# A change to a kernel

A Trainium2 kernel in Tile for eight cores. Each change is traced through the code before it is run; then its result is given, and at the end why.

## The inputs

From the reference program:

~~~python
kernel_name = 'mk_conv_preact_d1_conv_nhwc768_9e1717'
_drawn_inputs = setup_float32
def setup_float32(seed: int = 0):
    np.random.seed(seed)
    _w = jnp.asarray
    def _rec_inputs():
        import jax
        import jax.numpy as jnp
        _gk = jax.random.key(0)
        x = -0.0001538 + 1 * jax.random.normal(jax.random.fold_in(_gk, 1), (8, 32, 32, 768), jnp.float32)
        return x
    x = _rec_inputs()
    def _L0_conv_setup():
        import jax, jax.numpy as jnp
        import numpy as np
        B, Hs, Ws, DIM = (8, 32, 32, 768)
        NH, HD = (12, 64)
        def get_rel_pos(size, rel_pos):
            coords = jnp.arange(size)[:, None] - jnp.arange(size)[None, :] + (size - 1)
            return rel_pos[coords]
        key = jax.random.key(0)
        ks = jax.random.split(key, 7)
        inv = 1.0 / np.sqrt(DIM)
        return {'x': jax.random.normal(ks[0], (B, Hs, Ws, DIM), jnp.float32), 'qkv_w': jax.random.normal(ks[1], (3 * DIM, DIM), jnp.float32) * inv, 'qkv_b': jax.random.normal(ks[2], (3 * DIM,), jnp.float32) * 0.02, 'proj_w': jax.random.normal(ks[3], (DIM, DIM), jnp.float32) * inv, 'proj_b': jax.random.normal(ks[4], (DIM,), jnp.float32) * 0.02, 'rel_pos_h': jax.random.normal(ks[5], (2 * Hs - 1, HD), jnp.float32) * 0.02, 'rel_pos_w': jax.random.normal(ks[6], (2 * Ws - 1, HD), jnp.float32) * 0.02}
    _L0_conv_all = _L0_conv_setup()
    _L0_conv_in = {k: v for k, v in _L0_conv_all.items() if k in ('qkv_w', 'qkv_b', 'proj_w', 'proj_b', 'rel_pos_h', 'rel_pos_w', )}
    del _L0_conv_all
    return {
        "x": x,
        "L0_conv_qkv_w": _L0_conv_in["qkv_w"],
        "L0_conv_qkv_b": _L0_conv_in["qkv_b"],
        "L0_conv_proj_w": _L0_conv_in["proj_w"],
        "L0_conv_proj_b": _L0_conv_in["proj_b"],
        "L0_conv_rel_pos_h": _L0_conv_in["rel_pos_h"],
        "L0_conv_rel_pos_w": _L0_conv_in["rel_pos_w"],
    }
def setup_float32(seed=0):
    import zlib
    import numpy as np
    out = dict(_drawn_inputs(seed))
    spreads = {}
    factors = {'L0_conv_qkv_b': 2.739,
     'L0_conv_proj_b': 2.841,
     'L0_conv_rel_pos_h': 3.294,
     'L0_conv_rel_pos_w': 2.838}
    for name, (base, spread) in spreads.items():
        noise = np.random.default_rng([zlib.crc32(name.encode()), seed]).standard_normal(out[name].shape)
        drawn = base * np.exp(spread * noise) if base else spread * noise
        out[name] = jnp.asarray(drawn.astype(out[name].dtype))
    for name, factor in factors.items():
        out[name] = (out[name] * factor).astype(out[name].dtype)
    return out
def setup_inputs():
    return {k: jnp.asarray(v).astype(jnp.bfloat16) for k, v in setup_float32(0).items()}
~~~

## The kernel

This version passes the check below.

~~~python
from collections import deque
from concourse import mybir
import concourse.bass as bass
from concourse.libnrt import CoreAddress
from concourse.masks import make_identity
from concourse.replica_groups import get_dma_mask_from_physical, logical_to_physical_core_id
AF = mybir.ActivationFunctionType
ALU = mybir.AluOpType
AX = mybir.AxisListType
bf = mybir.dt.bfloat16
f32 = mybir.dt.float32
PSUM = bass.MemoryType.PSUM
C = 768
L = 1024
NH, HD = 12, 64
NP = NH // 2
NG = NP // 2
KC = C // 128
NT = L // 128
QB = 256
NQB = L // QB
NU = NT // 2
G = 32
CG = C // G
ST = 32
TOP = 79.0
RS_MAX, RS_MIN = 1e32, 1e-34
SCALE = HD ** -0.5
KORD = (0, 2, 1, 3, 4, 5)
def input_shard_spec():
    return {"x": (("core_a", "core_b", "hbm"), None, None, None)}
def kernel(tc, ins, outs):
    nc = tc.nc
    x = ins["x"].rearrange("b h w c -> (b h w) c")
    wqkv = ins["L0_conv_qkv_w"]
    bqkv = ins["L0_conv_qkv_b"]
    wp = ins["L0_conv_proj_w"]
    bp = ins["L0_conv_proj_b"]
    rph = ins["L0_conv_rel_pos_h"]
    rpw = ins["L0_conv_rel_pos_w"]
    of = outs[0].rearrange("b h w c -> b (h w) c")
    with tc.sbuf_pool(name="keep", bufs=1) as kp, tc.tile_pool(name="psum", bufs=1, space=PSUM) as pp, \
         tc.tile_pool(name="dram", bufs=1, space=bass.MemoryType.DRAM) as dp:
        def ps_s(name, shape=(128, 2, 512), dt=f32):
            return pp.tile(list(shape), dt, name=name, tag="s", bufs=2)
        def ps_w(shape, dt, name):
            return pp.tile(shape, dt, name=name, tag="w", bufs=2)
        def ps_o(shape, dt, name):
            return pp.tile(shape, dt, name=name, tag="o", bufs=2)
        xk = [kp.tile([128, C], bf, name=f"xk{t}") for t in range(NT)]
        V = kp.tile([128, NT, NH, HD + 1], bf, name="V")
        WpT = kp.tile([128, KC, C], bf, name="WpT")
        ao = [kp.tile([128, C], bf, name=f"ao{t}") for t in range(NT)]
        nshift = kp.tile([128, NG, 2, NQB], f32, name="nshift")
        rs_all = kp.tile([128, NQB, NP, 4], f32, name="rs_all")
        ident = kp.tile([128, 128], bf, name="ident")
        anyi = kp.tile([1, 1], mybir.dt.int32, name="anyi")
        bp_b = kp.tile([128, C], bf, name="bp_b")
        Qg, Kg, Rg, QO, KO = ([None] * NG for _ in range(5))
        def alloc_group(pool, g):
            Qg[g] = pool.tile([128, 2, L], bf, name=f"Q{g}")
            Kg[g] = pool.tile([128, 2, L], bf, name=f"K{g}")
            QO[g] = pool.tile([128, 2, L], bf, name=f"QO{g}")
            KO[g] = pool.tile([128, 2, L], bf, name=f"KO{g}")
        alloc_group(kp, NG - 1)
        saved = [[dp.tile([128, 2, L], bf, name=f"sv{g}_{i}") for i in range(4)] for g in range(NG - 1)]
        def scores(qb, p, u, t=None):
            g, r = divmod(p, 2)
            w = QB if t is None else 128
            q0 = qb * QB + (0 if t is None else t * 128)
            nk = 512 // w
            ps = ps_s("s")
            sv = ps[:].rearrange("p e (k q) -> p e k q", q=w)
            for k in range(nk):
                ks = slice((nk * u + k) * 128, (nk * u + k + 1) * 128)
                for e, (ka, qa) in enumerate(((Kg[g], Qg[g]), (KO[g], QO[g]))):
                    nc.tensor.matmul(sv[:, e, k], ka[:, r, ks], qa[:, r, q0:q0 + w], start=True, stop=True)
            pt = kp.tile([128, 2, 512], bf, name="P", bufs=12)
            nc.scalar.activation(pt[:], ps[:], AF.Exp, bias=nshift[:, g, r, qb:qb + 1])
            return pt
        class Av:
            def __init__(self, qb, p, units, t=None):
                self.qb, self.p, self.t, self.i, self.po = qb, p, t, 0, None
                self.w = QB if t is None else 128
                self.nk = 512 // self.w
                self.ts = (0, 1) if t is None else (t,)
                self.units = [pt[:].rearrange("p e (k q) -> p e k q", q=self.w) for pt in units]
                self.todo = [(tt, e) for tt in self.ts for e in range(2)]
            def piece(self):
                if self.i == 0:
                    self.po = ps_o([128, 2, 2, HD + 1], f32, "o")
                t, e = self.todo[self.i]
                c0 = t * 128 if self.t is None else 0
                for kt in range(NT):
                    nc.tensor.matmul(self.po[:, t, e, :], self.units[kt // self.nk][:, e, kt % self.nk, c0:c0 + 128],
                                     V[:, kt, 2 * self.p + e, :], start=(kt == 0), stop=(kt == NT - 1))
                self.i += 1
                if self.i < len(self.todo):
                    return False
                t0, t1 = self.ts[0], self.ts[-1] + 1
                rs = rs_all[:, self.qb, self.p, 2 * t0:2 * t1].rearrange("p (t e) -> p t e", e=2)
                nc.vector.reciprocal(rs, self.po[:, t0:t1, :, HD])
                for t in self.ts:
                    dst = ao[2 * self.qb + t][:, 2 * self.p * HD:(2 * self.p + 2) * HD].rearrange("p (e d) -> p e d", d=HD)
                    nc.vector.tensor_tensor(dst, self.po[:, t, :, 0:HD],
                                            rs[:, t - t0].unsqueeze(2).to_broadcast([128, 2, HD]), ALU.mult)
                return True
        unit_no = 0
        avq = deque()
        others = deque()
        state = {"v": False}
        def run_others(limit):
            while others and others[0][0] <= limit:
                others.popleft()[1]()
        def av_pieces(n):
            for _ in range(n):
                if not avq or not state["v"]:
                    return
                if avq[0].piece():
                    a = avq.popleft()
                    if a.p == NP - 1:
                        queue_project([2 * a.qb + t for t in a.ts])
        def step(qb, p, t=None):
            nonlocal unit_no
            while len(avq) > 1:
                assert state["v"]
                av_pieces(1)
            units = []
            for u in range(NU if t is None else NU // 2):
                units.append(scores(qb, p, u, t))
                unit_no += 1
                if t is not None:
                    av_pieces((0, 4 if len(avq) > 1 or len(avq[0].todo) > 2 else 2)[u])
                elif state["v"]:
                    av_pieces((0, 1, 1, 2)[u] if len(avq) < 2 else (1, 2, 2, 3)[u])
                run_others(unit_no)
            avq.append(Av(qb, p, units, t))
        with tc.sbuf_pool(name="ph1", bufs=1) as p1:
            for g in range(NG - 1):
                alloc_group(p1, g)
            OH = p1.tile([64, L], bf, name="OH")
            xT = p1.tile([128, KC, L], bf, name="xT")
            WV = p1.tile([128, KC, C], bf, name="WV")
            WQ, WK = [None] * NG, [None] * NG
            bqk = p1.tile([128, 12], f32, name="bqk")
            bv_b = p1.tile([128, C], bf, name="bv_b")
            b12 = p1.tile([12, 128], bf, name="b12")
            rt = p1.tile([63, 2, 2, HD], bf, name="rt")
            for t in range(NT):
                (nc.scalar if t % 2 else nc.sync).dma_start(out=xk[t][:], in_=x[t * 128:(t + 1) * 128, :])
            pin = tc.keep_in_program_order
            def load_t(dst, src):
                for c in range(KC):
                    nc.sync.dma_start(out=dst[:, c, :], in_=src[:, c * 128:(c + 1) * 128], transpose=True)
            def load_qk(g):
                WQ[g] = p1.tile([128, KC, 256], bf, name="WQ", bufs=2)
                load_t(WQ[g], wqkv[g * 256:(g + 1) * 256, :])
                WK[g] = p1.tile([128, KC, 256], bf, name="WK", bufs=2)
                load_t(WK[g], wqkv[C + g * 256:C + (g + 1) * 256, :])
            load_qk(0)
            load_t(WV, wqkv[2 * C:3 * C, :])
            load_qk(1)
            load_t(WpT, wp)
            zero = p1.tile([128, 512], bf, name="zero")
            nc.vector.memset(zero[:], 0.0)
            warm = p1.tile([1, 2], f32, name="warm")
            nc.vector.memset(warm[:], 0.0)
            nc.scalar.activation(warm[:, 1:2], warm[:, 0:1], AF.Sqrt)
            one = p1.tile([128, ST], bf, name="one")
            nc.vector.memset(one[:], 1.0)
            Gt = p1.tile([128, 3 * 128], bf, name="Gt")
            pin(nc.gpsimd.memset(Gt[:], 1.0))
            pin(nc.gpsimd.affine_select(out=Gt[:], in_=Gt[:], pattern=[[1, 3 * 128]], compare_op=ALU.is_ge,
                                        fill=0.0, base=0, channel_multiplier=-CG))
            pin(nc.gpsimd.affine_select(out=Gt[:], in_=Gt[:], pattern=[[-1, 3 * 128]], compare_op=ALU.is_ge,
                                        fill=0.0, base=CG - 1, channel_multiplier=CG))
            Gm = p1.tile([128, 3, 3 * 128], bf, name="Gm")
            make_identity(nc, ident[:])
            half = p1.tile([20, 1], f32, name="half")
            pin(nc.gpsimd.memset(half[:], 0.5))
            pin(nc.gpsimd.dma_start(out=b12[:], in_=bqkv[0:1536].rearrange("(m p) -> m p", p=128)))
            for i, r in enumerate((rph, rpw)):
                for d in range(2):
                    pin(nc.gpsimd.dma_start(out=rt[:, i, d, :], in_=r[:, :]))
            pin(nc.gpsimd.dma_start(out=bv_b[:], in_=bqkv[1536:2304].partition_broadcast(128)))
            pin(nc.gpsimd.dma_start(out=bp_b[:], in_=bp[:].partition_broadcast(128)))
            J = p1.tile([63, 63], bf, name="J")
            pin(nc.gpsimd.memset(J[:], 0.0))
            pin(nc.gpsimd.affine_select(out=J[:], in_=J[:], pattern=[[1, 63]], compare_op=ALU.not_equal,
                                    fill=1.0, base=-62, channel_multiplier=1))
            TB = [p1.tile([128, 32, 4, 32], bf, name=f"TB{i}") for i in range(2)]
            two = p1.tile([128, 2], bf, name="two")
            pin(nc.gpsimd.memset(two[:], 0.0))
            pin(nc.gpsimd.memset(two[0:64, 0:1], 1.0))
            pin(nc.gpsimd.memset(two[64:128, 1:2], 1.0))
            wps = ps_o([128, 512], f32, "wps")
            def keep_clock(n, cols=512):
                for _ in range(n):
                    pin(nc.tensor.matmul(wps[:, 0:cols], zero[:, 0:128], zero[:, 0:cols], start=True, stop=True))
            keep_clock(3)
            gps = [ps_s("gps")[:, 0], ps_s("gps")[:, 0], ps_w([128, 512], f32, "gps")[:]]
            near = ((0, 2), (0, 3), (1, 3))
            for c, (lo, hi) in enumerate(near):
                gp = gps[c][:, lo * 128:hi * 128]
                pin(nc.tensor.matmul(gp, Gt[:, c * 128:(c + 1) * 128], Gt[:, lo * 128:hi * 128], start=True, stop=True))
                pin(nc.vector.tensor_copy(Gm[:, c, lo * 128:hi * 128], gp))
            xs = [ps_s("xs", (128, 2, L), bf) for _ in range(2)]
            xw = [ps_w([128, L], bf, "xw") for _ in range(2)]
            xps = [xs[0][:, 0], xs[0][:, 1], xs[1][:, 0], xs[1][:, 1], xw[0][:], xw[1][:]]
            st = ps_o([128, KC, 2, ST], f32, "st")
            def tr_x(t):
                for c in range(KC):
                    pin(nc.tensor.transpose(xps[c][:, t * 128:(t + 1) * 128], xk[t][:, c * 128:(c + 1) * 128], ident[:]))
            x2s = {}
            def square(t):
                x2 = x2s[t] = p1.tile([128, L], bf, name="sq", bufs=4)
                if t == NT - 1:
                    x2b = x2s[NT] = p1.tile([128, 256], bf, name="sqb")
                    pin(nc.vector.tensor_tensor(x2[:, 0:512], xk[t][:, 0:512], xk[t][:, 0:512], ALU.mult))
                    nc.scalar.activation(x2b[:], xk[t][:, 512:C], AF.Square)
                else:
                    pin(nc.vector.tensor_tensor(x2[:, 0:C], xk[t][:], xk[t][:], ALU.mult))
            def sums(t, i):
                for c in range(KC):
                    if i == 0:
                        src = xk[t][:, c * 128:(c + 1) * 128]
                    elif t == NT - 1 and c > 3:
                        src = x2s[NT][:, (c - 4) * 128:(c - 3) * 128]
                    else:
                        src = x2s[t][:, c * 128:(c + 1) * 128]
                    pin(nc.tensor.matmul(st[:, c, i, :], src, one[:], start=(t == 0 and i == 0 and c == 0),
                                         stop=(t == NT - 1 and i == 1 and c == KC - 1), skip_group_check=True))
            for t in range(NT):
                square(t)
            for f, t in ((0, 0), (2, 0), (0, 1), (2, 1), (1, 0), (1, 1), (0, 2), (1, 2), (0, 3), (2, 2), (1, 3), (0, 4), (2, 3),
                         (1, 4), (0, 5), (1, 5), (0, 6), (2, 4), (1, 6), (0, 7), (1, 7), (2, 5)):
                if f == 2:
                    tr_x(t)
                else:
                    sums(t, f)
            sh = p1.tile([128, 2, KC, 2], bf, name="sh")
            pin(nc.vector.tensor_scalar(sh[:, 0], st[:, :, :, 0], 1.0 / (CG * L), None, ALU.mult))
            pin(nc.vector.scalar_tensor_tensor(sh[:, 1], st[:, :, :, 0], 1.0 / (CG * L), sh[:, 0], ALU.mult, ALU.subtract))
            pcw = ps_o([128, 512], f32, "st")
            pc = pcw[:, 0:12].rearrange("p (c a k) -> p c a k", c=3, a=2)
            pairs = [(c, c2) for c in range(3) for c2 in range(*near[c])]
            for i in range(2):
                shv = sh[:, i].rearrange("p (a c) k -> p c a k", c=3)
                for c, c2 in pairs:
                    pin(nc.tensor.matmul(pc[:, c], Gm[:, c2, c * 128:(c + 1) * 128], shv[:, c2], start=(i == 0 and (c, c2) == pairs[0]),
                                         stop=(i == 1 and (c, c2) == pairs[-1]), skip_group_check=True))
                if i == 0:
                    tr_x(6)
            for t in range(7, NT):
                tr_x(t)
            gs = p1.tile([128, 5, 3, 2], f32, name="gs")
            pin(nc.scalar.activation(gs[:, 1], pc[:, :, :, 0], AF.Square))
            pin(nc.vector.tensor_copy(gs[:, 0], pc[:, :, :, 0]))
            pin(nc.vector.tensor_tensor(gs[:, 2], pc[:, :, :, 1], gs[:, 1], ALU.subtract))
            pin(nc.vector.tensor_scalar(gs[:, 2], gs[:, 2], 0.0, 1e-5, ALU.max, ALU.add))
            pin(nc.scalar.activation(gs[:, 2], gs[:, 2], AF.Sqrt))
            pin(nc.vector.reciprocal(gs[:, 3], gs[:, 2]))
            pin(nc.vector.scalar_tensor_tensor(gs[:, 4], gs[:, 0], -1.0, gs[:, 3], ALU.mult, ALU.mult))
            pb12 = ps_o([128, 12], bf, "pb12")
            pin(nc.tensor.transpose(pb12[:], b12[:], ident[0:12, 0:12]))
            for _ in range(4):
                pin(nc.tensor.matmul(pcw[:, 256:512], zero[:, 0:128], zero[:, 0:256], start=True, stop=True))
            for n in range(2):
                ns = slice(n * 512, (n + 1) * 512)
                for c in KORD:
                    a, b = (gs[:, i, c % 3, c // 3:c // 3 + 1] for i in (3, 4))
                    if c in (2, 3) or (n == 1 and c == 5):
                        pin(nc.scalar.activation(xT[:, c, ns], xps[c][:, ns], AF.Identity, bias=b, scale=a))
                    else:
                        pin(nc.vector.tensor_scalar(xT[:, c, ns], xps[c][:, ns], a, b, ALU.mult, ALU.add))
                    if n == 0 and c == KORD[0]:
                        pin(nc.vector.tensor_copy(bqk[:, 0:6], pb12[:, 0:6]))
                        pin(nc.vector.tensor_scalar(bqk[:, 6:12], pb12[:, 6:12], SCALE, None, ALU.mult))
            for i in range(2):
                pin(nc.gpsimd.memset(TB[i][:].bitcast(mybir.dt.uint32), 0))
            identf = p1.tile([128, 128], f32, name="identf")
            pin(nc.gpsimd.tensor_copy(identf[:], ident[:]))
            ones1 = p1.tile([1, 128], f32, name="ones1")
            pin(nc.gpsimd.memset(ones1[:], 1.0))
            OHv = OH[:].rearrange("p (h w) -> p h w", w=32)
            pin(nc.gpsimd.tensor_copy(OHv[0:32], ident[0:32, 0:32].unsqueeze(2).to_broadcast([32, 32, 32])))
            pin(nc.gpsimd.tensor_copy(OHv[32:64], ident[32:64, 32:64].unsqueeze(1).to_broadcast([32, 32, 32])))
            pin(nc.gpsimd.memset(V[:, :, :, HD:HD + 1], 1.0))
            def table(i):
                tab = p1.tile([128, 64], bf, name="tab", bufs=2)
                pj = ps_o([128, 63], f32, "pj")
                nc.tensor.matmul(pj[:], rt[:, i, :, :].rearrange("j d c -> j (d c)"), J[:], start=True, stop=True)
                nc.vector.tensor_copy(tab[:, 0:63], pj[:])
                for e in range(2):
                    row = tab[64 * e:64 * e + 64, 0:63]
                    win = bass.AP(row.tensor, row.offset, [row.ap[0], [1, 32], [1, 32]])
                    if e:
                        nc.scalar.activation(TB[i][64 * e:64 * e + 64, :, 2 * e + i, :], win, AF.Copy)
                    else:
                        nc.vector.tensor_copy(TB[i][64 * e:64 * e + 64, :, 2 * e + i, :], win)
            nms, sqs = {}, {}
            def qk(g, kind, r, n, ps=None, eng="dve"):
                m = 2 * g + r
                ns = slice(n * 512, (n + 1) * 512)
                W, dst = (WQ[g], Qg[g]) if kind == "q" else (WK[g], Kg[g])
                if ps is None:
                    ps = ps_w([128, 512], f32, "qk")[:]
                for c in KORD:
                    nc.tensor.matmul(ps, W[:, c, r * 128:(r + 1) * 128], xT[:, c, ns], start=(c == KORD[0]), stop=(c == KORD[-1]))
                scale = 1.0 if kind == "q" else SCALE
                bcol = bqk[:, m:m + 1] if kind == "q" else bqk[:, 6 + m:7 + m]
                if eng == "act":
                    nc.scalar.activation(dst[:, r, ns], ps, AF.Identity, bias=bcol, scale=scale)
                else:
                    nc.vector.tensor_scalar(dst[:, r, ns], ps, scale, bcol, ALU.mult, ALU.add)
                if n == 1:
                    sq = p1.tile([128, L], bf, name="sq", bufs=4)
                    nc.vector.tensor_tensor(sq[:], dst[:, r, :], dst[:, r, :], ALU.mult)
                    sqs[g, kind, r] = sq
            def norms(g, rs, kind, r):
                nr, i = len(rs), rs.index(r)
                if (g, rs) not in nms:
                    nms[g, rs] = p1.tile([128, 28], f32, name="nmx", bufs=2)
                nmx = nms[g, rs]
                pn = ps_o([128, NT, 2], f32, "pn")
                sq = sqs.pop((g, kind, r))
                for t in range(NT):
                    nc.tensor.matmul(pn[:, t, :], sq[:, t * 128:(t + 1) * 128], two[:], start=(t == 0), stop=(t == NT - 1),
                                     skip_group_check=True)
                if kind == "q":
                    nc.vector.tensor_reduce(nmx[:, 8 * i:8 * i + 8].rearrange("p (e q) -> p e q", q=NQB),
                                            pn[:].rearrange("p (q t) e -> p e q t", t=2), axis=AX.X, op=ALU.max)
                else:
                    nc.vector.tensor_reduce(nmx[:, 8 * nr + 2 * i:8 * nr + 2 * i + 2], pn[:].rearrange("p t e -> p e t"),
                                            axis=AX.X, op=ALU.max)
            def relh(g, b, eng="dve"):
                if Rg[g] is None:
                    Rg[g] = p1.tile([128, 2, L], bf, name="R")
                Qv = Qg[g][:].rearrange("p r (h w) -> p r h w", w=32)
                Rv = Rg[g][:].rearrange("p r (h w) -> p r h w", w=32)
                ps = ps_w([128, 8, 2, 32], f32, "relh")
                for j in range(8):
                    h = b * 8 + j
                    nc.tensor.matmul(ps[:, j], TB[0][:, 31 - h].rearrange("p g k -> p (g k)"), Qv[:, :, h, :],
                                     start=(j == 0), stop=(j == 7), skip_group_check=True)
                dst = Rv[:, :, b * 8:b * 8 + 8, :].rearrange("p r h w -> p h r w")
                if eng == "act":
                    nc.scalar.activation(dst, ps[:], AF.Copy)
                else:
                    nc.vector.tensor_copy(dst, ps[:])
            def relw(g, b):
                Qv = Qg[g][:].rearrange("p r (h w) -> p r h w", w=32)
                Rv = Rg[g][:].rearrange("p r (h w) -> p r h w", w=32)
                ps = ps_w([128, 8, 2, 32], f32, "relw")
                for j in range(8):
                    w = b * 8 + j
                    nc.tensor.matmul(ps[:, j], TB[1][:, 31 - w].rearrange("p g k -> p (g k)"), Qv[:, :, :, w],
                                     start=(j == 0), stop=(j == 7), skip_group_check=True)
                for r in range(2):
                    dst = Rv[:, r, :, b * 8:b * 8 + 8]
                    nc.vector.tensor_tensor(dst, ps[:, :, r, :].rearrange("p w h -> p h w"), dst, ALU.add)
            def bounds(g, rs):
                nr = len(rs)
                nq, nk, nt = 8 * nr, 10 * nr, 14 * nr
                nmx = nms[g, rs]
                for i, r in enumerate(rs):
                    nc.vector.tensor_reduce(nmx[:, nk + 4 * i:nk + 4 * i + 4], Rg[g][:, r, :].rearrange("p (q t) -> p q t", t=QB),
                                            axis=AX.X, op=ALU.max)
                yield
                pt1 = ps_o([nt, 128], f32, "pt1")
                nc.tensor.transpose(pt1[:], nmx[:, 0:nt], identf[:])
                m1 = p1.tile([nt, 4], f32, name="m1", bufs=2)
                nc.vector.tensor_reduce(m1[:], pt1[:].rearrange("p (a b) -> p a b", b=32), axis=AX.X, op=ALU.max)
                nc.vector.tensor_reduce(m1[0:nk, 0:1], m1[0:nk], axis=AX.X, op=ALU.max)
                nc.gpsimd.tensor_tensor(m1[0:nk, 0:1], m1[0:nk, 0:1], half[0:nk, 0:1], ALU.pow)
                yield
                pt2 = ps_o([1, 4, nt], f32, "pt2")
                for a in range(4):
                    nc.tensor.matmul(pt2[:, a, :], m1[:, a:a + 1], identf[0:nt, 0:nt], start=(a == 0), stop=(a == 3),
                                     skip_group_check=True)
                bd = p1.tile([1, 128], f32, name="bd", bufs=2)
                fl = p1.tile([1, 4, nt], f32, name="fl", bufs=2)
                nc.vector.tensor_copy(fl[:], pt2[:])
                nc.vector.tensor_tensor(bd[:, 32:32 + nq].rearrange("p (m q) -> p m q", q=NQB),
                                        fl[:, 0, 0:nq].rearrange("p (m q) -> p m q", q=NQB),
                                        fl[:, 0, nq:nk].unsqueeze(2).to_broadcast([1, 2 * nr, NQB]), ALU.mult)
                for i in range(nr):
                    flr = fl[:, :, nk + 4 * i:nk + 4 * i + 4].rearrange("p (e i) q -> p e i q", i=2)
                    nc.vector.tensor_tensor(bd[:, 64 + 8 * i:72 + 8 * i].rearrange("p (e q) -> p e q", q=NQB),
                                            flr[:, :, 0, :], flr[:, :, 1, :], ALU.add)
                nc.vector.scalar_tensor_tensor(bd[:, 80:80 + nq], bd[:, 32:32 + nq], 1.01, bd[:, 64:64 + nq], ALU.mult, ALU.add)
                nc.vector.tensor_reduce(bd[:, 96:96 + 4 * nr].rearrange("p (r q) -> p r q", q=NQB),
                                        bd[:, 80:80 + nq].rearrange("p (r e q) -> p r q e", r=nr, e=2), axis=AX.X, op=ALU.max)
                nc.vector.tensor_scalar(bd[:, 104:104 + 4 * nr], bd[:, 96:96 + 4 * nr], TOP, 0.0, ALU.subtract, ALU.max)
                yield
                pt3 = ps_o([128, 4 * nr], f32, "pt3")
                nc.tensor.matmul(pt3[:], ones1[:], bd[:, 104:104 + 4 * nr], start=True, stop=True)
                nc.vector.tensor_scalar(nshift[:, g, rs[0]:rs[-1] + 1].rearrange("p r q -> p (r q)"), pt3[:], -1.0, None, ALU.mult)
                yield
            def swap_k(g, r):
                q = nc.sync if g else nc.gpsimd
                q.dma_start(out=KO[g][64:128, r, :], in_=Kg[g][64:128, r, :])
                q.dma_start(out=Kg[g][64:128, r, :], in_=OH[0:64])
            def swap_q(g):
                q = nc.sync if g else nc.gpsimd
                q.dma_start(out=QO[g][64:128], in_=Qg[g][64:128])
                q.dma_start(out=QO[g][0:64], in_=Rg[g][64:128])
                q.dma_start(out=Qg[g][64:128], in_=Rg[g][0:64])
            for g in range(NG):
                for r in range(2):
                    nc.gpsimd.dma_start(out=KO[g][0:64, r, :], in_=OH[0:64])
            bvv = bv_b[:].rearrange("p (a h d) -> p a h d", a=2, d=HD)
            def vproj(t, n):
                ps = ps_w([128, 384], f32, "v")
                for c in range(KC):
                    nc.tensor.matmul(ps[:], xT[:, c, t * 128:(t + 1) * 128], WV[:, c, n * 384:(n + 1) * 384],
                                     start=(c == 0), stop=(c == KC - 1))
                nc.vector.tensor_tensor(V[:, t, 6 * n:6 * n + 6, 0:HD], ps[:].rearrange("p (h d) -> p h d", d=HD),
                                        bvv[:, n], ALU.add)
            def queue(items, lo, hi):
                total, acc = sum(c for c, _ in items), 0.0
                for c, f in items:
                    acc += c
                    others.append((lo + (hi - lo) * acc / total, f))
            def save(g):
                for d, src in zip(saved[g], (Qg[g], QO[g], Kg[g], KO[g])):
                    nc.sync.dma_start(out=d[:], in_=src[:])
            RS = (0, 1)
            def qk0(kind, engs, pools):
                pst = {}
                for n in range(2):
                    for r in range(2):
                        if pools[n] == "o":
                            ps = ps_o([128, 512], f32, "qk0")[:]
                        else:
                            if r not in pst:
                                pst[r] = ps_s("qk0")
                            ps = pst[r][:, n]
                        qk(0, kind, r, n, ps, engs[2 * n + r])
                        yield
            def q0(n):
                ns = slice(n * 512, (n + 1) * 512)
                if n == 0:
                    ps = [ps_o([128, 512], f32, "qk0")[:] for _ in range(2)]
                else:
                    pst = ps_s("qk0")
                    ps = [pst[:, r] for r in range(2)]
                for c in KORD:
                    for r in range(2):
                        nc.tensor.matmul(ps[r], WQ[0][:, c, r * 128:(r + 1) * 128], xT[:, c, ns], start=(c == KORD[0]), stop=(c == KORD[-1]))
                for r in range(2):
                    if (n, r) == (0, 1):
                        nc.vector.tensor_scalar(Qg[0][:, r, ns], ps[r], 1.0, bqk[:, r:r + 1], ALU.mult, ALU.add)
                    else:
                        nc.scalar.activation(Qg[0][:, r, ns], ps[r], AF.Identity, bias=bqk[:, r:r + 1])
                    if n == 1:
                        sq = sqs[0, "q", r] = p1.tile([128, L], bf, name="sq", bufs=4)
                        nc.vector.tensor_tensor(sq[:], Qg[0][:, r, :], Qg[0][:, r, :], ALU.mult)
            q0(0)
            table(0)
            q0(1)
            table(1)
            for b in range(4):
                relh(0, b, ("act", "dve")[b % 2])
            for r in RS:
                norms(0, RS, "q", r)
            for b in range(4):
                relw(0, b)
            swap_q(0)
            gen = qk0("k", ("act", "dve", "act", "act"), "ss")
            for _ in range(4):
                next(gen)
            vlist = [(t, n) for t in range(NT) for n in range(2)]
            vproj(*vlist[0])
            norms(0, RS, "k", 0)
            vproj(*vlist[1])
            norms(0, RS, "k", 1)
            pin(nc.scalar.activation(warm[:, 1:2], warm[:, 0:1], AF.Exp))
            bgen = bounds(0, RS)
            next(bgen)
            swap_k(0, 0)
            swap_k(0, 1)
            vproj(*vlist[2])
            next(bgen)
            vproj(*vlist[3])
            vproj(*vlist[4])
            next(bgen)
            vproj(*vlist[5])
            next(bgen)
            def set_v():
                state["v"] = True
            queue([(1.2, lambda a=a: vproj(*a)) for a in vlist[6:]] + [(0, set_v)], 0, 2 * NU)
            for g in range(1, NG):
                def load(g=g):
                    if WQ[g] is None:
                        load_qk(g)
                def qki(kind, r, g=g):
                    return [(1.6, lambda n=n: qk(g, kind, r, n)) for n in range(2)]
                def nrm(rs, kind, r, g=g):
                    return (0.3, lambda: norms(g, rs, kind, r))
                rel = [(0.4, lambda g=g, b=b: relh(g, b)) for b in range(4)] + [(0.4, lambda g=g, b=b: relw(g, b)) for b in range(4)]
                k0, k1 = qki("k", 0), qki("k", 1)
                sq = (0, lambda g=g: swap_q(g))
                sk = [(0, lambda g=g, r=r: swap_k(g, r)) for r in range(2)]
                sv = (0, lambda g=g: save(g - 1))
                items = [sv, (0, load)] + qki("q", 0) + qki("q", 1)
                if g == 1:
                    b0 = bounds(g, RS)
                    nb = (0.9, lambda b0=b0: next(b0))
                    items += [rel[0], k0[0], rel[1], nrm(RS, "q", 0), k0[1], rel[2], rel[3], nrm(RS, "q", 1), k1[0], rel[4], rel[5],
                              rel[6], rel[7], sk[0], nrm(RS, "k", 0), k1[1], sq, (0.8, lambda: None), nrm(RS, "k", 1), nb, sk[1],
                              nb, (1.8, lambda: None), nb, nb]
                    queue(items, 2 * NU, 7 * NU)
                else:
                    r0, r1 = (0,), (1,)
                    b0, b1 = bounds(g, r0), bounds(g, r1)
                    nb0, nb1 = (0.9, lambda b0=b0: next(b0)), (0.9, lambda b1=b1: next(b1))
                    items += [rel[0], k0[0], rel[1], nrm(r0, "q", 0), k0[1], rel[2], rel[3], nrm(r1, "q", 1), rel[4], rel[5],
                              rel[6], rel[7], sq, nrm(r0, "k", 0), sk[0], nb0, nb0, (0.9, lambda: None), nb0, nb0]
                    queue(items, 7 * NU, 15 * NU - 1)
                    queue(k1 + [sk[1], (1.0, lambda: None), nrm(r1, "k", 1), nb1, nb1, (0.9, lambda: None), nb1, nb1], 15 * NU - 1, 17 * NU - 1)
            others.append((17 * NU - 1, lambda: None))
            for p in range(4):
                for qb in range(NQB):
                    step(qb, p)
            step(0, 4)
            run_others(1e9)
        with tc.sbuf_pool(name="ph2", bufs=1) as p2:
            evs = [p2.tile([128, 7, C], bf, name=f"ev{t}") for t in range(NT)]
            aT = [p2.tile([128, KC, 128], bf, name=f"aT{t}") for t in range(NT)]
            def tr(tt, c0, c1, pool=ps_w, eng=nc.vector):
                pt = pool([128, 4, 128], bf, "aTp")
                for c in range(c0, c1):
                    nc.tensor.transpose(pt[:, c - c0, :], ao[tt][:, c * 128:(c + 1) * 128], ident[:])
                if eng is nc.scalar:
                    nc.scalar.activation(aT[tt][:, c0:c1, :], pt[:, 0:c1 - c0, :], AF.Copy)
                else:
                    eng.tensor_copy(aT[tt][:, c0:c1, :], pt[:, 0:c1 - c0, :])
            def mm_proj(py, tt, n, c0, c1, start, stop):
                for c in range(c0, c1):
                    nc.tensor.matmul(py, aT[tt][:, c, :], WpT[:, c, n * 384:(n + 1) * 384],
                                     start=(start and c == c0), stop=(stop and c == c1 - 1))
            def queue_project(tiles):
                if tiles[-1] == NT - 1:
                    return
                xbs = {}
                def trx(tt):
                    tr(tt, 4, 6)
                    xbs[tt] = p2.tile([128, C], f32, name="xb", bufs=2)
                    nc.vector.tensor_tensor(xbs[tt][:], xk[tt][:], bp_b[:], ALU.add)
                def pr(tt, n):
                    py = ps_w([128, 384], f32, "py")
                    mm_proj(py[:], tt, n, 0, KC, True, True)
                    nc.vector.tensor_tensor(ao[tt][:, n * 384:(n + 1) * 384], py[:], xbs[tt][:, n * 384:(n + 1) * 384], ALU.add)
                items = [lambda tt=tt: trx(tt) for tt in tiles]
                items += [lambda tt=tt, n=n: pr(tt, n) for tt in tiles for n in range(2)]
                for i, f in enumerate(items):
                    others.append((unit_no + ((i + 1) // 2 if len(tiles) > 1 else i + 1), f))
            for tt in range(NT):
                others.append((unit_no + 1 + tt, lambda tt=tt: tr(tt, 0, 4)))
            step(0, 5)
            for qb in range(1, NQB):
                for t in range(2):
                    for p in (4, 5):
                        step(qb, p, t)
            while len(avq) > 1:
                av_pieces(1)
            run_others(1e9)
            tt = NT - 1
            onesr = p2.tile([1, 128], bf, name="onesr")
            nc.vector.memset(onesr[:], 1.0)
            pys = []
            for n in range(2):
                ns = slice(n * 384, (n + 1) * 384)
                pys.append(ps_w([128, 384], f32, "pyl"))
                nc.tensor.matmul(pys[n][:], ident[:], xk[tt][:, ns], start=True, stop=False)
                nc.tensor.matmul(pys[n][:], onesr[:], bp_b[0:1, ns], start=False, stop=False)
                mm_proj(pys[n][:], tt, n, 0, 4, False, False)
            def small(shape, dt, name):
                return ps_s(name, shape, dt)
            tr(tt, 4, 5, small, nc.scalar)
            while avq:
                av_pieces(1)
            for n in range(2):
                mm_proj(pys[n][:], tt, n, 4, 5, False, False)
            tr(tt, 5, 6, small, nc.scalar)
            ex8 = p2.tile([128, 8], f32, name="ex8")
            rsv = rs_all[:].rearrange("p a b c -> p (a b c)")
            nc.vector.tensor_reduce(ex8[:, 0:1], rsv, axis=AX.X, op=ALU.max)
            nc.vector.tensor_reduce(ex8[:, 1:2], rsv, axis=AX.X, op=ALU.min)
            nc.vector.tensor_scalar(ex8[:, 2:3], ex8[:, 0:1], RS_MAX, None, ALU.is_gt)
            nc.vector.tensor_scalar(ex8[:, 3:4], ex8[:, 1:2], RS_MIN, None, ALU.is_lt)
            nc.vector.tensor_tensor(ex8[:, 4:5], ex8[:, 2:3], ex8[:, 3:4], ALU.add)
            nc.vector.memset(ex8[:, 5:6], 1.0)
            pf = ps_o([1, 1], f32, "pf")
            nc.tensor.matmul(pf[:], ex8[:, 4:5], ex8[:, 5:6], start=True, stop=True)
            flag = p2.tile([1, 8], f32, name="flag")
            nc.vector.tensor_copy(flag[:], pf[:].to_broadcast([1, 8]))
            flags = p2.tile([1, 8, 8], f32, name="flags")
            for n in range(2):
                mm_proj(pys[n][:], tt, n, 5, 6, False, True)
            nc.scalar.activation(ao[tt][:, 0:384], pys[0][:], AF.Copy)
            nc.vector.tensor_copy(ao[tt][:, 384:C], pys[1][:])
            halves = [slice(n * 384, (n + 1) * 384) for n in range(2)]
            parts = [(t, slice(0, 128), slice(0, C)) for t in range(NT - 2)]
            parts += [(NT - 2, slice(0, 128), cs) for cs in halves]
            parts += [(NT - 1, slice(k * 64, (k + 1) * 64), cs) for cs in halves for k in range(2)]
            with tc.collective(replica_groups=[list(range(8))], shared_outs=[e[:] for e in evs] + [flags[:]],
                               sems=len(parts) + 1) as cc:
                def exchange(lo, hi):
                    for arm in tc.SwitchCoreId([mybir.EngineType.Pool, mybir.EngineType.SP], n=512):
                        r = arm.logical % 8
                        base = arm.logical - r
                        dst = logical_to_physical_core_id(base, arm.node_id_4)
                        ca = CoreAddress.from_physical(dst)
                        if r:
                            mask = get_dma_mask_from_physical(int(arm) % 128, dst)
                            for i in range(lo, hi):
                                t, ps, cs = parts[i]
                                cc.remote_dma(evs[t][ps, r - 1, cs], ao[t][ps, cs], remote_sem=cc.sems[i], pid=ca.pnc,
                                              routing_id=ca.rid, dma_engine_mask=mask)
                        else:
                            if lo == 0:
                                cc.wait_entry_barrier(synchronizes=[])
                            n = sum(get_dma_mask_from_physical(logical_to_physical_core_id(base + k, arm.node_id_4), dst).bit_count()
                                    for k in range(1, 8))
                            for i in range(lo, hi):
                                t, ps, cs = parts[i]
                                ts = slice(t * 128 + ps.start, t * 128 + ps.stop)
                                if cs.start == 0 and ps.start == 0:
                                    (nc.gpsimd if t >= NT - 3 else nc.sync).dma_start(out=of[0, t * 128:(t + 1) * 128, :], in_=ao[t][:])
                                cc.wait_inc(cc.sems[i], n, acquire=[evs[t][ps, :, cs]])
                                nc.sync.dma_start(out=of[1:8, ts, cs].rearrange("b p c -> p b c"), in_=evs[t][ps, :, cs])
                exchange(0, len(parts) - 4)
                cc.remote_dma_broadcast_einops(flags[:], flag[:], remote_sem=cc.sems[-1], repeat="R p f -> S p R f")
                exchange(len(parts) - 4, len(parts))
                cc.wait_inc(cc.sems[-1], 16, acquire=[flags[:]])
            any8 = p2.tile([1, 1], f32, name="any8")
            nc.vector.tensor_reduce(any8[:], flags[:].rearrange("p r f -> p (r f)"), axis=AX.X, op=ALU.max)
            nc.vector.tensor_copy(anyi[:], any8[:])
        redo = nc.values_load(anyi[0:1, 0:1], min_val=0, max_val=1024)
        with tc.If(redo != 0):
            with tc.sbuf_pool(name="redo", bufs=1) as rp:
                stacks = []
                for g in range(NG):
                    if g == NG - 1:
                        stacks.append((Qg[g], QO[g], Kg[g], KO[g]))
                        continue
                    row = []
                    for i in range(4):
                        row.append(rp.tile([128, 2, L], bf, name=f"rs{g}_{i}"))
                        nc.sync.dma_start(out=row[i][:], in_=saved[g][i][:])
                    stacks.append(row)
                for tt in range(NT):
                    ts = slice(tt * 128, (tt + 1) * 128)
                    att = rp.tile([128, C], bf, name="att", bufs=2)
                    for h in range(NH):
                        p, e = divmod(h, 2)
                        g, r = divmod(p, 2)
                        qa, ka = stacks[g][e], stacks[g][2 + e]
                        ps = ps_s("rs")
                        for n in range(2):
                            nc.tensor.matmul(ps[:, n], qa[:, r, ts], ka[:, r, n * 512:(n + 1) * 512], start=True, stop=True)
                        sv = ps[:].rearrange("p a b -> p (a b)")
                        mx = rp.tile([128, 4], f32, name="mx", bufs=3)
                        nc.vector.tensor_reduce(mx[:, 0:1], sv, axis=AX.X, op=ALU.max)
                        nc.vector.tensor_scalar(mx[:, 1:2], mx[:, 0:1], -1.0, None, ALU.mult)
                        pr_ = rp.tile([128, L], bf, name="pr", bufs=2)
                        nc.scalar.activation(pr_[:], sv, AF.Exp, bias=mx[:, 1:2], accum_out=mx[:, 2:3])
                        nc.vector.reciprocal(mx[:, 3:4], mx[:, 2:3])
                        pt = ps_w([128, NT, 128], bf, "rpt")
                        for kt in range(NT):
                            nc.tensor.transpose(pt[:, kt, :], pr_[:, kt * 128:(kt + 1) * 128], ident[:])
                        pT = rp.tile([128, NT, 128], bf, name="pT", bufs=2)
                        nc.vector.tensor_copy(pT[:], pt[:])
                        po = ps_o([128, HD], f32, "rpo")
                        for kt in range(NT):
                            nc.tensor.matmul(po[:], pT[:, kt, :], V[:, kt, h, 0:HD], start=(kt == 0), stop=(kt == NT - 1))
                        nc.vector.tensor_scalar(att[:, h * HD:(h + 1) * HD], po[:], mx[:, 3:4], None, ALU.mult)
                    pt = ps_w([128, KC, 128], bf, "rat")
                    for c in range(KC):
                        nc.tensor.transpose(pt[:, c, :], att[:, c * 128:(c + 1) * 128], ident[:])
                    aTr = rp.tile([128, KC, 128], bf, name="aTr", bufs=2)
                    nc.vector.tensor_copy(aTr[:], pt[:])
                    xr = rp.tile([128, C], f32, name="xr", bufs=2)
                    nc.vector.tensor_tensor(xr[:], xk[tt][:], bp_b[:], ALU.add)
                    mine = rp.tile([128, C], bf, name="mine", bufs=2)
                    for n in range(2):
                        ns = slice(n * 384, (n + 1) * 384)
                        py = ps_w([128, 384], f32, "rpy")
                        for c in range(KC):
                            nc.tensor.matmul(py[:], aTr[:, c, :], WpT[:, c, ns], start=(c == 0), stop=(c == KC - 1))
                        nc.vector.tensor_tensor(mine[:, ns], py[:], xr[:, ns], ALU.add)
                    every = rp.tile([128, 8, C], bf, name="every", bufs=2)
                    with tc.collective(replica_groups=[list(range(8))], shared_outs=[every[:]], sems=1) as rc:
                        rc.remote_dma_broadcast_einops(every[:], mine[:], remote_sem=rc.sems[0], repeat="R p f -> S p R f")
                        rc.wait_inc(rc.sems[0], 16, acquire=[every[:]])
                    nc.sync.dma_start(out=of[:, ts, :].rearrange("b p c -> p b c"), in_=every[:])
~~~

## The check

Each version is built for the chip and then run in the instruction-level simulator with its race detector on. The run must end, and the outputs must be finite and agree with the reference within bounds. A version can fail by a data race, a semaphore race, a deadlock, NaN or inf, wrong values, a read of memory that it has not written, or a refusal by the build. The simulator fills memory that was never written with NaN and refuses most reads of bytes that still belong to an earlier tile. Tile gives a tile its slot at its first write; tiles of one tag take their slots in the order in which the code first writes them, while other ready work may be reordered; a deadlock over slots is found when the kernel is built.

## Change 1, to the kernel above

~~~diff
--- before.py
+++ after.py
@@ -180,8 +180,7 @@
             pin(nc.gpsimd.memset(half[:], 0.5))
             pin(nc.gpsimd.dma_start(out=b12[:], in_=bqkv[0:1536].rearrange("(m p) -> m p", p=128)))
             for i, r in enumerate((rph, rpw)):
-                for d in range(2):
-                    pin(nc.gpsimd.dma_start(out=rt[:, i, d, :], in_=r[:, :]))
+                pin(nc.gpsimd.dma_start(out=rt[:, i], in_=r[:, :].unsqueeze(1).to_broadcast([63, 2, HD])))
             pin(nc.gpsimd.dma_start(out=bv_b[:], in_=bqkv[1536:2304].partition_broadcast(128)))
             pin(nc.gpsimd.dma_start(out=bp_b[:], in_=bp[:].partition_broadcast(128)))
             J = p1.tile([63, 63], bf, name="J")
@@ -555,7 +554,7 @@
                 items = [lambda tt=tt: trx(tt) for tt in tiles]
                 items += [lambda tt=tt, n=n: pr(tt, n) for tt in tiles for n in range(2)]
                 for i, f in enumerate(items):
-                    others.append((unit_no + ((i + 1) // 2 if len(tiles) > 1 else i + 1), f))
+                    others.append((unit_no + ((i + 1) // 2 if len(tiles) > 1 else (0, 1, 3)[i]), f))
             for tt in range(NT):
                 others.append((unit_no + 1 + tt, lambda tt=tt: tr(tt, 0, 4)))
             step(0, 5)
@@ -595,7 +594,7 @@
             pf = ps_o([1, 1], f32, "pf")
             nc.tensor.matmul(pf[:], ex8[:, 4:5], ex8[:, 5:6], start=True, stop=True)
             flag = p2.tile([1, 8], f32, name="flag")
-            nc.vector.tensor_copy(flag[:], pf[:].to_broadcast([1, 8]))
+            nc.gpsimd.tensor_copy(flag[:], pf[:].to_broadcast([1, 8]))
             flags = p2.tile([1, 8, 8], f32, name="flags")
             for n in range(2):
                 mm_proj(pys[n][:], tt, n, 5, 6, False, True)
@@ -607,6 +606,8 @@
             parts += [(NT - 1, slice(k * 64, (k + 1) * 64), cs) for cs in halves for k in range(2)]
             with tc.collective(replica_groups=[list(range(8))], shared_outs=[e[:] for e in evs] + [flags[:]],
                                sems=len(parts) + 1) as cc:
+                def send_flags():
+                    cc.remote_dma_broadcast_einops(flags[:], flag[:], remote_sem=cc.sems[-1], repeat="R p f -> S p R f")
                 def exchange(lo, hi):
                     for arm in tc.SwitchCoreId([mybir.EngineType.Pool, mybir.EngineType.SP], n=512):
                         r = arm.logical % 8
@@ -617,6 +618,8 @@
                             mask = get_dma_mask_from_physical(int(arm) % 128, dst)
                             for i in range(lo, hi):
                                 t, ps, cs = parts[i]
+                                if i == len(parts) - 4:
+                                    send_flags()
                                 cc.remote_dma(evs[t][ps, r - 1, cs], ao[t][ps, cs], remote_sem=cc.sems[i], pid=ca.pnc,
                                               routing_id=ca.rid, dma_engine_mask=mask)
                         else:
@@ -624,6 +627,7 @@
                                 cc.wait_entry_barrier(synchronizes=[])
                             n = sum(get_dma_mask_from_physical(logical_to_physical_core_id(base + k, arm.node_id_4), dst).bit_count()
                                     for k in range(1, 8))
+                            send_flags()
                             for i in range(lo, hi):
                                 t, ps, cs = parts[i]
                                 ts = slice(t * 128 + ps.start, t * 128 + ps.stop)
@@ -631,9 +635,7 @@
                                     (nc.gpsimd if t >= NT - 3 else nc.sync).dma_start(out=of[0, t * 128:(t + 1) * 128, :], in_=ao[t][:])
                                 cc.wait_inc(cc.sems[i], n, acquire=[evs[t][ps, :, cs]])
                                 nc.sync.dma_start(out=of[1:8, ts, cs].rearrange("b p c -> p b c"), in_=evs[t][ps, :, cs])
-                exchange(0, len(parts) - 4)
-                cc.remote_dma_broadcast_einops(flags[:], flag[:], remote_sem=cc.sems[-1], repeat="R p f -> S p R f")
-                exchange(len(parts) - 4, len(parts))
+                exchange(0, len(parts))
                 cc.wait_inc(cc.sems[-1], 16, acquire=[flags[:]])
             any8 = p2.tile([1, 1], f32, name="any8")
             nc.vector.tensor_reduce(any8[:], flags[:].rearrange("p r f -> p (r f)"), axis=AX.X, op=ALU.max)
~~~

### Trace

1. The hunks in order.
 - Hunk 1: the four loads of `rt[:, i, d, :]` become two loads of `rt[:, i]`, with source `r[:, :].unsqueeze(1).to_broadcast([63, 2, HD])`, on the Pool queue.
 - Hunk 2: in `queue_project`, for a single tile, the due offsets `i + 1` become `(0, 1, 3)[i]`; this touches `others`, `aT`, `xb`, tag "w".
 - Hunk 3: `flag` [1, 8] f32 in SBUF is written by `nc.gpsimd.tensor_copy` from `pf[:]`, where `pf` is a tile of tag "o".
 - Hunk 4: new `send_flags()` wraps the broadcast of `flag` into `flags` with `cc.sems[-1]`.
 - Hunks 5 and 6: `send_flags()` is called inside the arms of `tc.SwitchCoreId`, before part `len(parts) - 4` on senders and before the loop on the receiver.
 - Hunk 7: the two `exchange` calls and the broadcast between them become one `exchange(0, len(parts))`.

2. Hunk 1, shapes. `rt` is [63, 2, 2, 64], so `rt[:, i]` is [63, 2, 64]. The source `r` is [63, 64]; `unsqueeze(1)` gives [63, 1, 64], and the broadcast gives [63, 2, 64] with step 0 in the middle dim. Does a repeated source harm a DMA? The Trainium skill's DMA page, in its rules, says that a source may repeat while a destination may not. The destination names each element once. The partition is dim 0 on the SBUF side, and the later steps are 64 and 1 elements, inside the row of 256. The dtype is bf16 on both sides. The reader is `table(i)`, through `rt[:, i, :, :].rearrange("j d c -> j (d c)")`, which sees the same bytes: d = 0 and d = 1 both equal `r`. The last dim remains contiguous. This hunk closes.

3. Hunk 2, indices. With one tile, `items` has one `trx` and two `pr`, so i = 0, 1, 2, and `(0, 1, 3)` has three entries. With two tiles (from `step(0, 5)`'s `Av`, whose `ts` is (0, 1)), the old branch is taken. When `tiles[-1] == NT - 1` the function returns. No index is out of range.

4. Does `others` remain in a usable order? `run_others` looks only at `others[0]`, pops from the left, and never sorts. Entries are appended in order trx, pr 0, pr 1, so `pr` cannot overtake `trx`, whatever the due value. A due value of `unit_no + 0` means that `trx` may run in the `run_others(unit_no)` which follows the `av_pieces` call that queued it.

5. Are the operands of `trx` ready then? `queue_project` is called after `avq[0].piece()` returned True, hence after the `tensor_tensor` into `ao[2 * qb + t]` for p = 5 has been issued. `trx` transposes `ao[tt]` columns 512 to 767, which are heads 8 to 11, pairs 4 and 5. Pair 4 of the same t goes before pair 5 in `avq`. The reads therefore follow the writes in program order.

6. Is `aT[tt][:, 0:4]` written before `pr`? The eight entries `tr(tt, 0, 4)` are appended before `step(0, 5)` with dues `unit_no + 1 + tt`, ahead in the same deque. FIFO popping keeps them first. Columns 0 to 511 of `ao[tt]` are pairs 0 to 3, all of whose `Av` entries are ahead of (0, 4) and finished: the start of each `step` drains to at most one entry, and `step(0, 4)` leaves at most (3, 3) pending besides (0, 4). In `step(0, 5)` the opening `while` would drain (3, 3), if it were still pending, before any unit. So `ao` for tile 7 is ready before `tr(7, 0, 4)`.

7. Slots of `xb` (bufs 2). One tile: `trx`, `pr`, `pr`, then the next tile's `trx`. At most one or two allocations are live, and the writes of a new `xb` wait on `pr` entries already traced. Tag "w" sees `aTp` then `py`, `py`, each released within its closure. `pr` overwrites `ao[tt]` with the projection after `aT` has been read from it. The final `run_others(1e9)` empties the deque. Hunk 2 closes.

8. Hunk 3, the operand. `pf = ps_o([1, 1], f32, "pf")`, and `ps_o` allocates from `pp`, the pool opened as `tc.tile_pool(name="psum", bufs=1, space=PSUM)`. The matmul into `pf[:]` confirms the memory. The changed line is `nc.gpsimd.tensor_copy(flag[:], pf[:].to_broadcast([1, 8]))`, a Pool instruction with a PSUM source. Can the Pool engine read PSUM at all? The Trainium skill's PSUM page answers no: GpSimd has neither a read nor a write port there, and any GpSimd op with a PSUM operand fails the back end's verifier. Could automatic engine choice move it? The call names `nc.gpsimd`, not `nc.any`, so the engine is fixed. Could it sit on a path not built? It stands at top level in the `ph2` block, in straight-line code traced once for every build. No path avoids it.

9. Do other Pool instructions in the kernel read PSUM? `nc.gpsimd.tensor_tensor(m1[0:nk, 0:1], ...)` works on `m1` and `half`, both SBUF. `nc.gpsimd.tensor_copy(identf[:], ident[:])` and the two `OHv` copies use SBUF. All memsets and selects target SBUF tiles. The changed copy is the only one with a PSUM operand.

10. Hunks 4 to 7, counts. `parts` has 6 + 2 + 4 = 12 entries, so `len(parts) - 4` is 8 and `sems` is 13. A sender's loop over `range(0, 12)` calls `send_flags()` once at i = 8. The receiver calls it once, after `wait_entry_barrier` since `lo == 0`. Each core thus issues one broadcast, and the wait `cc.wait_inc(cc.sems[-1], 16, acquire=[flags[:]])` stays after the switch. In the original, the receiver sent the flags after waiting for 8 parts; now it sends them sooner, and no sender waits for anything of the receiver's besides flags and entry. No circular wait appears.

11. Is a broadcast inside a `SwitchCoreId` arm for Pool and SP accepted by the builder? The printed lines do not show which engine `remote_dma_broadcast_einops` issues on, nor how its preparation behaves in an arm. That remains open, and it can matter only if the build gets past the copy of step 8. On reuse, `cc.sems[-1]` has index 12 while the parts use 0 to 11, so the semaphores stay distinct.

12. Weighing. Hunks 1 and 2 close on shapes and on FIFO order. The move of the flag broadcast keeps one send per core and leaves one question about the builder. The certain fault is the Pool copy out of `pf`: it is independent of schedule and data, and it is met when the kernel is built, before any simulated instruction. The forecast is a refusal by the build over a GpSimd operand in PSUM.

Verdict before the run: the build refuses it (chance of passing: 2 in 100).

### Result

The version was refused by the build.

~~~text
ValueError: I-3250 (InstTensorCopy): ins[0], tensor 'pf_3247', is in PSUM, which the Pool engine (nc.gpsimd) cannot read or write, and the compiler refuses it. Issue this instruction on nc.vector or nc.scalar, or give it a tensor in SBUF
~~~

## Trying a fix

Step 8 found this fault: `ins[0]`, tensor `pf_3247`, is the [1, 1] tile `pf` of tag "o" in PSUM, read by the Pool `tensor_copy` into `flag`. The repair needs an engine that reads PSUM; VectorE also keeps the copy off Pool's queue. Step 9 finds no second such line.

~~~diff
--- before.py
+++ after.py
@@ -595,5 +595,5 @@
             nc.tensor.matmul(pf[:], ex8[:, 4:5], ex8[:, 5:6], start=True, stop=True)
             flag = p2.tile([1, 8], f32, name="flag")
-            nc.gpsimd.tensor_copy(flag[:], pf[:].to_broadcast([1, 8]))
+            nc.vector.tensor_copy(flag[:], pf[:].to_broadcast([1, 8]))
             flags = p2.tile([1, 8, 8], f32, name="flags")
             for n in range(2):
~~~

VectorE may read `pf` from PSUM and write the eight words of `flag` in SBUF, so this message cannot return. No count or space changes. The risk is the question left open in step 11: `send_flags()` now runs inside the arms of `tc.SwitchCoreId`, where the builder may refuse the broadcast or where its engine may not be among Pool and SP. That fault would have been hidden until now. Chance of passing: 42 in 100.

The patched version passed the check.

The pass confirms that the Pool read of `pf` was the only thing the check refused; the patched version was not run on a chip. The patch cures the fault and gives up only the move of this copy to Pool. The broadcast inside the arms, the repeated source of `rt[:, i]` and the offsets `(0, 1, 3)` ran together, none of them tested alone. The code shows no other place to mend.

## Why change 1 failed

The rule that decides the case is that GpSimd has no PSUM port, so a Pool instruction with a PSUM operand is refused; the message gives it, and so does the Trainium skill's PSUM page. Before the change the same copy was `nc.vector.tensor_copy`, and VectorE may read PSUM.

On a chip. The build refuses this version, so no program exists and nothing reaches a chip.

The trace in hindsight. Step 8 decided it: the pool behind `ps_o`, the fixed engine name and the missing GpSimd port. Step 10 is false where it says that "the receiver sent the flags after waiting for 8 parts". `cc.wait_inc` only declares a gain and by default executes nothing, so the original receiver held for no parts; later accesses to the acquired slices of `evs` wait. The verdict did not rest on this. Step 11 left open whether the broadcast is accepted inside an arm. The patched version keeps both `send_flags()` calls, the broadcast `rt` load and `(0, 1, 3)[i]`, and it passed, so this check accepts all of them.

To carry over. When a change puts an instruction on `nc.gpsimd`, follow each operand through its allocation helper to the pool's `space=`. One PSUM operand is enough for a refusal.
